# A change to a kernel

A Trainium2 kernel in raw Bass. Each change is traced through the code before it is run; then its result is given, and at the end why.

## The inputs

The reference program's inputs, by name, type and shape:

~~~text
x: float32 [6250, 256]
src: int32 [106250]
dst: int32 [106250]
edge_attr_64: float32 [106250, 64]
L0_gnn_W: float32 [256, 256]
L0_gnn_A: float32 [1, 576]
L1_gnn_W_in: float32 [256, 256]
L1_gnn_b_in: float32 [256]
L1_gnn_W_agg: float32 [3, 256, 256]
L1_gnn_W_self: float32 [3, 256, 256]
L1_gnn_b_hid: float32 [3, 256]
L1_gnn_W_out: float32 [256, 256]
L1_gnn_b_out: float32 [256]
L2_gnn_W_f: float32 [128, 256]
L2_gnn_W_b: float32 [128, 256]
L2_gnn_bias_param: float32 [256]
L3_gnn_W: float32 [256, 256]
~~~

## The kernel

This version passes the check below. Parts that the changes do not touch are left out, as marked.

~~~python
import concourse.bass as bass
from concourse import mybir
# ... lines 3 to 8 stand in the diff
AX = mybir.AxisListType
P = 128
N_NODES = 6250
N_EDGES = 106250
F = 256
E_DIM = 64
NT = -(-N_NODES // P)
NPAD = NT * P
LAST = N_NODES - (NT - 1) * P
J = 8
GE = P * J
NG = -(-N_EDGES // GE)
S = NG * J
EPAD = NG * GE
TAIL = N_EDGES - (NG - 1) * GE
PAD_NODE = NPAD - 1
BIG = 2.0 ** 126
H = F // 2
W0 = F + 4
C_ONE, C_SRC = F, F + 1
EPS = 1e-5
ALPHA = 0.2
def copy(eng, out, in_):
    return eng.tensor_scalar(out, in_, 1.0, None, ALU.mult)
def row_on_all(row):
    return row.rearrange("(a n) -> a n", a=1).to_broadcast([P, row.shape[0]])
def is_int(t, least):
    return isinstance(t, int) and t >= least
class Chain:
    def __init__(self, eng, sem, base=0):
        self.eng, self.sem, self.base, self.n = eng, sem, base, 0
    def __call__(self, ins):
        self.n += 1
        ins.then_inc(self.sem, 1)
        self.eng.wait_ge(self.sem, self.base + self.n)
class Kernel:
    def __init__(self, nc, ctx, ins, out):
        self.nc, self.ctx, self.ins, self.out = nc, ctx, ins, out
        self.scopes = {}
        sb, dram = self.sb, self.dram
        self.rec_by_dst = dram("rec_by_dst", [EPAD, 2], I32)
        self.rec_by_src = dram("rec_by_src", [EPAD, 2], I32)
        self.key_row = dram("key_row", [EPAD], I32)
# ... lines 52 to 55 left out
        self.bounds = sb("bounds", [1, 2, 2, NG], I32)
        self.ident = sb("ident", [P, P], FP32)
        self.ones = sb("ones", [P, P], FP32)
        self.before = sb("before", [P, P], FP32)
        self.col = sb("col", [P, P], FP32)
        self.node_id = sb("node_id", [P, NT], FP32)
        self.tile_no = sb("tile_no", [P, NT], FP32)
        self.neg_base = sb("neg_base", [P, NT], FP32)
    def sb(self, name, shape, dt):
        return self.ctx.enter_context(self.nc.sbuf_tensor(name, shape, dt))
    def ps(self, name, shape, dt):
        return self.ctx.enter_context(self.nc.psum_tensor(name, shape, dt))
    def sem(self, scope, name):
        if scope not in self.scopes:
            self.scopes[scope] = handles = []
            scope.callback(self.nc.all_engine_barrier)
            scope.callback(self.nc.clear_and_free_semaphores, handles)
        self.scopes[scope].append(self.nc.alloc_semaphore(name))
        return self.scopes[scope][-1]
    def dram(self, name, shape, dt):
        return self.nc.dram_tensor(name, shape, dt, kind="Internal").ap()
    def constants(self):
        nc = self.nc
        with ExitStack() as c:
            filled = self.sem(c, "filled")
            made = self.sem(c, "made")
            ids_made = self.sem(c, "ids_made")
            cast = self.sem(c, "cast")
            iot = c.enter_context(nc.sbuf_tensor("iot", [P, P], I32))
            iob = c.enter_context(nc.sbuf_tensor("iob", [P, NT], I32))
            ion = c.enter_context(nc.sbuf_tensor("ion", [P, NT], I32))
            block = c.enter_context(nc.Block())
            @block.gpsimd
            def _(pool):
                pool.memset(self.ident[:, :], 0.0).then_inc(filled, 1)
                pool.memset(self.ones[:, :], 1.0).then_inc(filled, 1)
                pool.memset(self.before[:, :], 1.0).then_inc(filled, 1)
                pool.iota(iot[:, :], pattern=[[1, P]], base=0, channel_multiplier=0).then_inc(ids_made, 1)
                pool.iota(iob[:, :], pattern=[[-P, NT]], base=0, channel_multiplier=0).then_inc(ids_made, 1)
                pool.iota(ion[:, :], pattern=[[P, NT]], base=0, channel_multiplier=1).then_inc(ids_made, 1)
                pool.wait_ge(filled, 3)
                pool.affine_select(out=self.ident[:, :], in_=self.ident[:, :], compare_op=ALU.not_equal, fill=1.0,
                                   base=0, pattern=[[-1, P]], channel_multiplier=1).then_inc(made, 1)
                pool.affine_select(out=self.before[:, :], in_=self.before[:, :], compare_op=ALU.is_gt, fill=0.0,
                                   base=0, pattern=[[1, P]], channel_multiplier=-1).then_inc(made, 1)
                pool.wait_ge(made, 2)
            @block.vector
            def _(dve):
                dve.wait_ge(ids_made, 3)
                dve.tensor_copy(self.col[:, :], iot[:, :]).then_inc(cast, 1)
                dve.tensor_copy(self.neg_base[:, :], iob[:, :]).then_inc(cast, 1)
                dve.tensor_copy(self.node_id[:, :], ion[:, :]).then_inc(cast, 1)
                dve.tensor_copy(self.tile_no[:, :], iot[:, 0:NT]).then_inc(cast, 1)
                dve.wait_ge(cast, 4)
    def edges(self):
        nc = self.nc
        src, dst = self.ins["src"], self.ins["dst"]
        attr = self.ins["edge_attr_64"]
        attr_full = attr[0:(NG - 1) * GE, :].rearrange("(g p j) d -> g p (j d)", p=P, j=J)
# ... lines 115 to 145 stand in the diff
            def _(sp):
                sp.wait_ge(padded, 1)
                for w, a in enumerate((src, dst)):
                    sp.dma_start(ids[:, w, 0:NG - 1, :],
                                 a[0:first].rearrange("(g p j) -> p g j", p=P, j=J)).then_inc(loaded, 16)
                    sp.dma_start(ids[0:whole, w, NG - 1, :],
                                 a[first:first + whole * J].rearrange("(p j) -> p j", j=J)).then_inc(loaded, 16)
# ... lines 153 to 185 stand in the diff
                step = Chain(dve, steps)
                step(dve.tensor_scalar(tile_i[:, :], ids[:, 0, :, :].rearrange("p g j -> p (g j)"),
# ... lines 188 to 196 stand in the diff
                step(dve.tensor_copy(total[:, :], pc[:, 1, 0:NT]))
                step(dve.tensor_tensor_scan(upto[:, :], ones_s[:, 0:NT], total[:, :], 0.0, ALU.mult, ALU.add))
# ... lines 199 to 233 stand in the diff
        with ExitStack() as c:
            def sb(name, shape, dt):
                return c.enter_context(nc.sbuf_tensor(f"{name}{order}", shape, dt))
            def sem(name):
                return self.sem(c, f"{name}{order}")
            rec = sb("rg_rec", [P, NG, J, 2], I32)
            key = sb("rg_key", [P, NG, J], FP32)
            ext = sb("rg_ext", [P, 2, NG], FP32)
            ext_i = sb("rg_exti", [1, 2, NG], I32)
            ext_t = sb("rg_extt", [NG, 2], FP32)
            pT = c.enter_context(nc.psum_tensor(f"rg_pT{order}", [P, 2, P], FP32))
            pR = c.enter_context(nc.psum_tensor(f"rg_pR{order}", [1, 2, P], FP32))
            got, steps, turned, found = sem("rg_got"), sem("rg_steps"), sem("rg_turned"), sem("rg_found")
            block = c.enter_context(nc.Block())
            @block.sync
            def _(sp):
                sp.dma_start(rec[:, :, :, :].rearrange("p g j c -> p g (j c)"),
                             rec_dram.rearrange("(g p j) c -> p g (j c)", p=P, j=J)).then_inc(got, 16)
            @block.vector
            def _(dve):
                step = Chain(dve, steps)
                dve.wait_ge(got, 16)
                step(dve.tensor_copy(key[:, :, :], rec[:, :, :, 1 - order]))
                step(dve.tensor_reduce(ext[:, 0, :], key[:, :, :], AX.X, ALU.min))
                step(dve.tensor_reduce(ext[:, 1, :], key[:, :, :], AX.X, ALU.max))
                dve.wait_ge(turned, 1)
                step(dve.tensor_reduce(ext_t[:, 0:1], pT[0:NG, 0, :], AX.X, ALU.min))
                step(dve.tensor_reduce(ext_t[:, 1:2], pT[0:NG, 1, :], AX.X, ALU.max))
                step(dve.tensor_scalar(ext_t[:, 1:2], ext_t[:, 1:2], float(P), None, ALU.add))
                dve.wait_ge(turned, 2)
                step(dve.tensor_copy(ext_i[:, :, :], pR[:, :, 0:NG]))
                shift = P.bit_length() - 1
                dve.tensor_scalar(self.bounds[0:1, order, :, :], ext_i[:, :, :], shift, None,
                                  ALU.logical_shift_right).then_inc(found, 1)
                dve.wait_ge(found, 1)
            @block.tensor
            def _(pe):
                pe.wait_ge(steps, 3)
                nc.tensor.transpose(pT[0:NG, 0, :], ext[:, 0, :], self.ident[:, :])
                nc.tensor.transpose(pT[0:NG, 1, :], ext[:, 1, :], self.ident[:, :]).then_inc(turned, 1)
                pe.wait_ge(steps, 6)
                nc.tensor.transpose(pR[:, 0, 0:NG], ext_t[:, 0:1], self.ident[0:NG, 0:NG])
                nc.tensor.transpose(pR[:, 1, 0:NG], ext_t[:, 1:2], self.ident[0:NG, 0:NG]).then_inc(turned, 1)
    def tiles_of_group(self, eng, order, g):
        return (eng.value_load(self.bounds[0:1, order, 0, bass.ds(g, 1)], min_val=0, max_val=NT - 1),
                eng.value_load(self.bounds[0:1, order, 1, bass.ds(g, 1)], min_val=1, max_val=NT))
    def aggregate(self, name, order, table, width, acc, at, zero, count=None):
# ... lines 281 to 283 left out
        R, GS = 4, 2
        SL, LAG = 4, 2
        tw = table.shape[1]
        with ExitStack() as c:
            def sb(nm, shape, dt):
                return c.enter_context(nc.sbuf_tensor(f"{name}_{nm}", shape, dt))
            def sem(nm):
                return self.sem(c, f"{name}_{nm}")
            rec = sb("rec", [P, R, J, 2], I32)
# ... lines 293 to 296 left out
            sums = c.enter_context(nc.psum_tensor(f"{name}_sums", [P, SL * 512], FP32))
            if count is not None:
                members = c.enter_context(nc.psum_tensor(f"{name}_members", [P, SL * 512], FP32))
# ... lines 300 to 304 left out
            hot_ready, sums_ready, steps, zeroed, added = sem("hot_ready"), sem("sums_ready"), sem("steps"), sem("zeroed"), sem("added")
            block = c.enter_context(nc.Block())
            n_zeroed = 2 + (1 if zero else 0) + (2 if count is not None else 0)
            @block.sync
            def _(sp):
                with sp.Fori(0, NG // R) as i:
                    for s in range(R):
                        sp.wait_ge(rec_free, i * R + (s + 1))
                        sp.wait_ge(rec_used, i * R + (s + 1))
                        sp.dma_start(rec[:, s, :, :].rearrange("p j c -> p (j c)"),
                                     recs[bass.ds(i * R + s, 1), :, :].rearrange("g p x -> (g p) x")).then_inc(rec_in[s], 16)
            @block.gpsimd
            def _(pool):
                with pool.Fori(0, NG // R) as i:
                    for s in range(R):
                        q = s % GS
                        pool.wait_ge(rec_in[s], i * 16 + 16)
                        pool.wait_ge(rows_free, i * R + (s + 1))
                        pool.sem_inc(pool_turns, 1)
                        for j in range(J):
                            pool.indirect_dma_start(
                                out=rows[:, q, j, :], out_offset=None, in_=table,
                                in_offset=bass.IndirectOffsetOnAxis(ap=rec[:, s, j, order:order + 1], axis=0),
                            ).then_inc(rows_in[q][j], 16)
            @block.vector
            def _(dve):
                dve.memset(one[:, :], 1.0).then_inc(zeroed, 1)
                dve.memset(sums[:, (SL - LAG) * 512:SL * 512], 0.0).then_inc(zeroed, 1)
                if zero:
                    dve.memset(acc[:, :, at:at + width], 0.0).then_inc(zeroed, 1)
# ... lines 335 to 338 left out
                dve.sem_inc(rec_free, R)
                dve.sem_inc(added, LAG)
                dve.sem_inc(hot_ready, 1)
# ... lines 342 to 350 left out
                def add_old(n, sl, b):
                    cell = acc[:, bass.ds(b, 1), at:at + width].rearrange("p a w -> p (a w)")
                    dve.wait_ge(added, n + LAG)
                    if count is not None:
                        many = count[:, bass.ds(b, 1)]
                        dve.tensor_tensor(many, many, members[:, bass.ds(sl * 512, 1)], ALU.add).then_inc(steps, 1)
                    dve.tensor_tensor(cell, cell, sums[:, bass.ds(sl * 512, width)], ALU.add).then_inc(added, 1)
                K = 2 if count is not None else 1
                with dve.Fori(0, NG // R) as i:
                    for s in range(R):
                        dve.wait_ge(rec_in[s], i * 16 + 16)
                        lo, hi = self.tiles_of_group(dve, order, i * R + s)
                        with dve.Fori(lo, hi) as b:
# ... lines 364 to 368 left out
                            dve.tensor_scalar(krel[:, :], rec[:, s, :, 1 - order], self.neg_base[:, bass.ds(b, 1)],
                                              None, ALU.add).then_inc(steps, 1)
                            dve.wait_ge(steps, n * K + 1)
                            dve.tensor_tensor(hot[:, bass.ds(sl * J, J), :], self.col[:, None, :].to_broadcast([P, J, P]),
                                              krel[:, :, None].to_broadcast([P, J, P]), ALU.is_equal).then_inc(hot_ready, 1)
# ... lines 374 to 382 left out
                        dve.sem_inc(rec_free, 1)
                for r in tiles:
# ... lines 385 to 388 left out
                    if count is not None:
                        dve.sem_inc(steps, 1)
# ... lines 391 to 396 left out
                if count is not None:
                    dve.wait_ge(steps, n * K)
                dve.sem_inc(rec_free, 1)
            @block.tensor
            def _(pe):
                pe.wait_ge(zeroed, n_zeroed)
                pe.sem_inc(rows_free, GS)
                pe.sem_inc(rec_used, R)
                pe.sem_inc(sums_ready, LAG)
# ... lines 406 to 409 left out
                with pe.Fori(0, NG // R) as i:
                    for s in range(R):
                        q = s % GS
                        lo, hi = self.tiles_of_group(pe, order, i * R + s)
                        with pe.Fori(lo, hi) as b:
# ... lines 415 to 418 left out
                            out = sums[:, bass.ds(sl * 512, width)]
                            for j in range(J):
                                pe.wait_ge(rows_in[q][j], (i * (R // GS) + (s // GS + 1)) * 16)
                                hot_j = hot[:, bass.ds(sl * J + j, 1), :].rearrange("p a n -> p (a n)")
                                for part in range(3):
                                    last = nc.tensor.matmul(out, hot_j, rows[:, q, j, part * width:(part + 1) * width],
                                                            start=(j == 0 and part == 0), stop=(j == J - 1 and part == 2))
                                if count is not None:
                                    last = nc.tensor.matmul(members[:, bass.ds(sl * 512, 1)], hot_j, one[:, :],
                                                            start=(j == 0), stop=(j == J - 1))
                            last.then_inc(sums_ready, 1)
# ... lines 430 to 432 left out
                        pe.sem_inc(rows_free, 1)
                        pe.sem_inc(rec_used, 1)
    def attention(self, acc, a_dst, degree):
        nc = self.nc
        table, rec_all, place, logit_e = self.tab_z, self.rec, self.place, self.logit_e
        recs = self.rec_by_dst.rearrange("(g p j) c -> g p (j c)", p=P, j=J)
        R, GS = 4, 2
        with ExitStack() as c:
            def sb(nm, shape, dt):
                return c.enter_context(nc.sbuf_tensor(f"at_{nm}", shape, dt))
            def ps(nm, shape):
                return c.enter_context(nc.psum_tensor(f"at_{nm}", shape, FP32))
            def sem(nm):
                return self.sem(c, f"at_{nm}")
            rec = sb("rec", [P, R, J, 2], I32)
            keys = sb("keys", [P, GS, GE], I32)
            rows = sb("rows", [P, GS, J, W0], FP32)
            moved = sb("moved", [P, GS, J, 2], I32)
            target = sb("target", [P, GS, J], I32)
# ... lines 452 to 466 left out
            keep = sb("keep", [P, 1], FP32)
# ... lines 468 to 478 left out
            copied, zeroed, steps, u_ready, ub_ready = sem("copied"), sem("zeroed"), sem("steps"), sem("u_ready"), sem("ub_ready")
            pen_ready, logit_ready, m_ready, fell_ready = sem("pen_ready"), sem("logit_ready"), sem("m_ready"), sem("fell_ready")
# ... lines 481 to 483 left out
            block = c.enter_context(nc.Block())
# ... lines 485 to 488 left out
            def _(sp):
                with sp.Fori(0, NG // R) as i:
                    for s in range(R):
                        q = s % GS
                        sp.wait_ge(rec_free, i * R + (s + 1))
                        sp.dma_start(rec[:, s, :, :].rearrange("p j c -> p (j c)"),
                                     recs[bass.ds(i * R + s, 1), :, :].rearrange("g p x -> (g p) x")).then_inc(rec_in[s], 16)
                        sp.wait_ge(keys_free, i * R + (s + 1))
                        sp.dma_start(keys[:, q, :],
                                     self.key_row.rearrange("(g e) -> g e", e=GE)[bass.ds(i * R + s, 1), :]
                                     .to_broadcast([P, GE])).then_inc(keys_in[q], 16)
            @block.gpsimd
            def _(pool):
                def scatter(g, q, reused):
                    if reused is not None:
                        pool.wait_ge(sent[q], reused)
                    pool.tensor_copy(moved[:, q, :, :], rec_all[:, bass.ds(g, 1), :, :].rearrange("p g j c -> p (g j) c")
                                     ).then_inc(copied, 1)
                    pool.tensor_copy(target[:, q, :], place[:, bass.ds(g * J, J)]).then_inc(copied, 1)
                    pool.wait_ge(copied, g * 2 + 2)
                    pool.sem_inc(pool_turns, 1)
# ... lines 510 to 514 left out
                def gather(g, s, q, rec_at):
                    pool.wait_ge(rec_in[s], rec_at)
                    pool.wait_ge(rows_free, g + 1)
                    pool.sem_inc(pool_turns, 1)
# ... lines 519 to 526 left out
                with pool.Fori(1, NG // R) as i:
# ... lines 528 to 533 left out
            def _(dve):
# ... lines 535 to 541 left out
                dve.sem_inc(rec_free, R)
                dve.sem_inc(keys_free, GS)
                dve.sem_inc(logit_ready, 1)
                dve.sem_inc(leaky_ready, 1)
                dve.sem_inc(added, 1)
# ... lines 547 to 552 left out
                def add_last(sl, b):
                    cell = acc[:, bass.ds(b, 1), 0:F].rearrange("p a w -> p (a w)")
                    return dve.scalar_tensor_tensor(cell, cell, keep_old[:, :], sums[:, bass.ds((1 - sl) * 512, F)],
                                                    ALU.mult, ALU.add)
                with dve.Fori(0, NG // R) as i:
                    for s in range(R):
# ... lines 559 to 562 left out
                        dve.tensor_tensor(u[:, :], rows[:, q, :, C_SRC],
                                          logit_e[:, bass.ds(g, 1), :].rearrange("p g j -> p (g j)"), ALU.add).then_inc(u_ready, 1)
                        dve.wait_ge(u_ready, g + 1)
                        dve.wait_ge(keys_in[q], (i * (R // GS) + (s // GS + 1)) * 16)
                        lo, hi = limits(dve, g)
                        with dve.Fori(lo, hi) as b:
# ... lines 569 to 574 left out
                            dve.wait_ge(logit_ready, n + 1)
                            dve.tensor_scalar(pen[:, :, :], keys[:, q, :].rearrange("p (e j) -> p j e", j=J),
                                              self.node_id[:, at_b], -BIG, ALU.not_equal, ALU.mult).then_inc(pen_ready, 1)
# ... lines 578 to 580 left out
                            dve.sem_inc(dve_turns, 1)
                            dve.tensor_tensor_reduce(out=logit[:, :, :], in0=u_on_nodes[:, :, :], in1=pen[:, :, :], scale=1.0,
                                                     scalar=-BIG, op0=ALU.add, op1=ALU.max,
                                                     accum_out=tmax[:, :]).then_inc(logit_ready, 1)
                            dve.wait_ge(logit_ready, n + 2)
# ... lines 586 to 588 left out
                            dve.tensor_scalar(mneg[:, :], mnew[:, :], -1.0, None, ALU.mult).then_inc(m_ready, 1)
# ... lines 590 to 594 left out
                            dve.scalar_tensor_tensor(leaky[:, :, :], shifted[:, :, :], ALPHA, shifted[:, :, :],
                                                     ALU.mult, ALU.max).then_inc(leaky_ready, 1)
                            dve.wait_ge(sums_ready, n + 1)
                            add_last(sl, b_last).then_inc(added, 1)
                            for half in range(2):
                                dve.wait_ge(turned, n * 2 + half + 1)
# ... lines 601 to 613 left out
                        dve.sem_inc(rec_free, 1)
                        dve.sem_inc(keys_free, 1)
# ... lines 616 to 621 left out
                dve.sem_inc(dve_turns, 1)
            @block.scalar
            def _(act):
                act.sem_inc(shifted_ready, 1)
                act.sem_inc(w_ready, 1)
                act.sem_inc(counted, 1)
                npair = act.alloc_register("at_act_pairs")
                act.reg_mov(npair, 0)
                with act.Fori(0, NG) as g:
                    lo, hi = limits(act, g)
                    with act.Fori(lo, hi) as b:
                        n = act.snap(npair)
                        act.wait_ge(logit_ready, n + 2)
# ... lines 635 to 642 left out
                        act.activation(keep[:, :], fell[:, :], ACT.Exp).then_inc(keep_ready, 1)
# ... lines 644 to 648 left out
            def _(pe):
                pe.wait_ge(zeroed, 6)
                pe.sem_inc(rows_free, GS)
                pe.sem_inc(sums_ready, 1)
# ... lines 653 to 656 left out
                with pe.Fori(0, NG // R) as i:
                    for s in range(R):
                        q = s % GS
                        g = i * R + s
                        lo, hi = limits(pe, g)
                        pe.wait_ge(rows_in[q], (i * (R // GS) + (s // GS + 1)) * (16 * J))
                        pe.wait_ge(u_ready, g + 1)
                        for j in range(J):
                            last = nc.tensor.transpose(u_on_nodes[:, j, :], u[:, j:j + 1].to_broadcast([P, P]), self.ident[:, :])
                        last.then_inc(ub_ready, 1)
                        with pe.Fori(lo, hi) as b:
# ... lines 668 to 670 left out
                            for j in range(J):
                                last = nc.tensor.transpose(w_turned[:, j, :], w[:, j, :], self.ident[:, :])
# ... lines 673 to 675 left out
                            for j in range(J):
                                if j % (J // 2) == 0:
                                    pe.wait_ge(w_e_ready, n * 2 + (j // (J // 2) + 1))
                                last = nc.tensor.matmul(sums[:, bass.ds(sl * 512, F)], w_e[:, j, :], rows[:, q, j, 0:F],
# ... lines 680 to 685 left out
    def product(self, name, terms, vectors, finish, finish_steps, prepare=None, prepare_steps=0, bufs=(), stores=()):
        nc = self.nc
        nk = len(terms)
        with ExitStack() as c:
            def sb(nm, shape, dt):
                return c.enter_context(nc.sbuf_tensor(f"{name}_{nm}", shape, dt))
            def sem(nm):
                return self.sem(c, f"{name}_{nm}")
# ... lines 694 to 706 left out
            pT = c.enter_context(nc.psum_tensor(f"{name}_pT", [P, 2, 4, P], FP32))
            pY = c.enter_context(nc.psum_tensor(f"{name}_pY", [P, 2, 512], FP32))
            loaded, prepared, fetched, turned, xT_ready = sem("loaded"), sem("prepared"), sem("fetched"), sem("turned"), sem("xT_ready")
# ... lines 710 to 721 left out
            def _(sp):
                for dst, src in loads:
                    sp.dma_start(dst, src).then_inc(loaded, 16)
                def body(t, s, used):
                    sp.wait_ge(finished, t + 1)
                    for rows, part in stores:
                        sp.dma_start(rows.rearrange("(b p) f -> b p f", p=P)[bass.ds(t, 1), :, :]
                                     .rearrange("b p f -> (b p) f"), part(buf, s)).then_inc(stored[s], 16)
                if stores:
                    over_tiles(sp, body)
                    for s in range(2):
                        sp.wait_ge(stored[s], 16 * len(stores) * ((NT + 1 - s) // 2))
# ... lines 734 to 756 left out
            def _(act):
                def fetch(t, s):
                    if prepare:
                        act.wait_ge(prepared, t + 1)
                    for k, (a, _) in enumerate(terms):
                        act.activation(xin[:, s, k, :], tile(a, t)[:, 0:F], ACT.Copy).then_inc(fetched, 1)
                fetch(0, 0)
                fetch(1, 1)
                def body(t, s, used):
                    act.wait_ge(turned, t + 1)
                    act.activation(xT[:, s, :, :], pT[:, s, 0:2 * nk, :], ACT.Copy).then_inc(xT_ready, 1)
                    if not is_int(t, NT - 2):
                        fetch(t + 2, s)
                over_tiles(act, body)
            @block.tensor
            def _(pe):
                def turn(t, s):
                    pe.wait_ge(fetched, (t + 1) * nk)
                    for k in range(nk):
                        for h in range(2):
                            last = nc.tensor.transpose(pT[:, s, 2 * k + h, :], xin[:, s, k, h * P:(h + 1) * P],
                                                       self.ident[:, :])
                    last.then_inc(turned, 1)
                def body(t, s, used):
# ... lines 781 to 785 left out
                    for k in range(nk):
                        for h in range(2):
                            last = nc.tensor.matmul(pY[:, s, 0:F], xT[:, s, 2 * k + h, :], weights[k][:, h, :],
# ... lines 789 to 794 left out
    def statistics(self, name, combine, steps_of_tile, setup=None, setup_steps=0, vectors=()):
        nc = self.nc
        with ExitStack() as c:
            def sem(nm):
                return self.sem(c, f"{name}_{nm}")
            vecs = [c.enter_context(nc.sbuf_tensor(f"{name}_v{k}", [P, v.shape[0]], FP32)) for k, v in enumerate(vectors)]
            ssteps, tsteps, loaded = sem("ssteps"), sem("tsteps"), sem("loaded")
            block = c.enter_context(nc.Block())
            @block.sync
            def _(sp):
                for dst, v in zip(vecs, vectors):
                    sp.dma_start(dst[:, :], row_on_all(v)).then_inc(loaded, 16)
            @block.vector
            def _(dve):
                if vectors:
                    dve.wait_ge(loaded, 16 * len(vectors))
                step = Chain(dve, ssteps)
                if setup:
                    setup(dve, step)
                with dve.Fori(0, NT) as t:
                    step = Chain(dve, tsteps, t * (steps_of_tile + 4))
                    combine(dve, step, t, vecs)
                    self.moments(dve, step, t)
                    assert step.n == steps_of_tile + 4
# ... lines 819 to 832 left out
            def _(dve):
                dve.tensor_scalar(var, var, EPS, None, ALU.add).then_inc(added, 1)
                dve.wait_ge(rooted, 1)
                dve.reciprocal(var, var).then_inc(inverted, 1)
                dve.wait_ge(inverted, 1)
            @block.scalar
            def _(act):
                act.wait_ge(added, 1)
                act.activation(var, var, ACT.Sqrt).then_inc(rooted, 1)
# ... lines 842 to 851 left out
    def load_nodes(self):
        nc = self.nc
        x, w_z, w_f, w_b = (self.ins[n] for n in ("x", "L0_gnn_W", "L2_gnn_W_f", "L2_gnn_W_b"))
        with ExitStack() as c:
            wr = c.enter_context(nc.sbuf_tensor("ln_w", [P, 4, F], FP32))
            pw = c.enter_context(nc.psum_tensor("ln_pw", [P, 4, 2, P], FP32))
            cleared, nodes_in, w_in, turned, kept = (self.sem(c, f"ln_{n}")
# ... lines 859 to 861 left out
            def _(sp):
                sp.dma_start(wr[:, 0:2, :], w_z.rearrange("(c m) k -> m c k", m=P)).then_inc(w_in, 16)
                sp.dma_start(wr[:, 2, :], w_f).then_inc(w_in, 16)
                sp.dma_start(wr[:, 3, :], w_b).then_inc(w_in, 16)
                sp.wait_ge(cleared, 1)
                sp.dma_start(self.x[:, 0:NT - 1, :], x[0:(NT - 1) * P, :].rearrange("(b p) f -> p b f", p=P)).then_inc(nodes_in, 16)
                sp.dma_start(self.x[0:LAST, NT - 1, :], x[(NT - 1) * P:N_NODES, :]).then_inc(nodes_in, 16)
                sp.wait_ge(nodes_in, 32)
            @block.vector
            def _(dve):
                dve.memset(self.x[:, NT - 1, :], 0.0).then_inc(cleared, 1)
                dve.wait_ge(turned, 1)
                for m in range(4):
                    dst = (self.w_z, self.w_fb)[m // 2]
                    dve.tensor_copy(dst[:, :, (m % 2) * P:(m % 2 + 1) * P], pw[:, m, :, :]).then_inc(kept, 1)
                dve.wait_ge(kept, 4)
            @block.tensor
            def _(pe):
                pe.wait_ge(w_in, 48)
                for m in range(4):
                    for h in range(2):
                        last = nc.tensor.transpose(pw[:, m, h, :], wr[:, m, h * P:(h + 1) * P], self.ident[:, :])
                last.then_inc(turned, 1)
    def degree_factors(self):
        nc = self.nc
        with ExitStack() as c:
            steps, rooted = (self.sem(c, f"df_{n}") for n in ("steps", "rooted"))
# ... lines 889 to 906 left out
            def _(act):
                act.wait_ge(steps, 4)
                for a in (self.r_in, self.r_out, safe):
                    act.activation(a[:, :], a[:, :], ACT.Sqrt).then_inc(rooted, 1)
    def finish_nodes(self):
        nc = self.nc
        CH = 7
        with ExitStack() as c:
            steps, stored = (self.sem(c, f"fn_{n}") for n in ("steps", "stored"))
            block = c.enter_context(nc.Block())
            @block.vector
            def _(dve):
                with dve.Fori(0, NT) as t:
                    step = Chain(dve, steps, t)
                    self.normalize(dve, step, t)
            @block.sync
            def _(sp):
                for b in range(0, NT - CH, CH):
                    sp.wait_ge(steps, b + CH)
                    sp.dma_start(self.out[b * P:(b + CH) * P, :].rearrange("(b p) f -> p b f", p=P),
                                 self.x[:, b:b + CH, :]).then_inc(stored, 16)
                b = NT - CH
                sp.wait_ge(steps, NT)
                sp.dma_start(self.out[b * P:(NT - 1) * P, :].rearrange("(b p) f -> p b f", p=P),
                             self.x[:, b:NT - 1, :]).then_inc(stored, 16)
                sp.dma_start(self.out[(NT - 1) * P:N_NODES, :], self.x[0:LAST, NT - 1, :]).then_inc(stored, 16)
                sp.wait_ge(stored, 16 * (NT // CH + 1))
def tile(a, t):
    return a[:, bass.ds(t, 1), :].rearrange("p b f -> p (b f)")
def build(nc, ins, out):
    with ExitStack() as ctx:
        k = Kernel(nc, ctx, ins, out)
        sb = k.sb
# ... lines 940 to 945 left out
        k.rest = sb("rest", [P, F], FP32)
# ... lines 947 to 957 left out
        with ExitStack() as c:
            def scoped(name, shape, dt):
                return c.enter_context(nc.sbuf_tensor(name, shape, dt))
# ... lines 961 to 1068 left out
~~~

## The check

Each version is built for the chip and then run in the instruction-level simulator with its race detector on. The run must end, and the outputs must be finite and agree with the reference within bounds. A version can fail by a data race, a semaphore race, a deadlock, NaN or inf, wrong values, a read of memory that it has not written, or a refusal by the build. The simulator fills memory that was never written with NaN and refuses most reads of bytes that still belong to an earlier tile.

## Change 1, to the kernel above

~~~diff
--- before.py
+++ after.py
@@ -3,6 +3,7 @@
 from contextlib import ExitStack
 FP32 = mybir.dt.float32
 I32 = mybir.dt.int32
+U8 = mybir.dt.uint8
 BF16 = mybir.dt.bfloat16
 ALU = mybir.AluOpType
 ACT = mybir.ActivationFunctionType
@@ -115,31 +116,38 @@
         first = (NG - 1) * GE
         whole, rest = TAIL // J, TAIL % J
         rec, place, logit_e = self.rec, self.place, self.logit_e
+        ATS = 4
+        assert (NG - 4) % ATS == 0 and J * E_DIM == 4 * P
         with ExitStack() as c:
             def sb(name, shape, dt):
                 return c.enter_context(nc.sbuf_tensor(name, shape, dt))
             def sem(name):
                 return self.sem(c, name)
             ids = sb("ids", [P, 2, NG, J], I32)
-            tile_i = sb("tile_i", [P, S], I32)
+            tile_i = place
             tile_f = sb("tile_f", [P, S], FP32)
-            is_b = sb("is_b", [P, S], FP32)
+            is_b = sb("is_b", [P, NT, S], U8)
             run = sb("run", [P, S], FP32)
-            here = sb("here", [P, S], FP32)
+            here = sb("here", [P, 2, S], FP32)
             place_f = sb("place_f", [P, S], FP32)
             ones_s = sb("ones_s", [P, S], FP32)
             counts = sb("counts", [P, NT], FP32)
             total = sb("total", [P, NT], FP32)
             upto = sb("upto", [P, NT], FP32)
             start = sb("start", [P, NT], FP32)
-            a_e = sb("a_e", [P, E_DIM], FP32)
-            at = sb("at", [P, 2, J, E_DIM], FP32)
-            prod = sb("prod", [P, J, E_DIM], FP32)
+            a_e = sb("a_e", [P, 2], FP32)
+            at = sb("at", [P, ATS, J, E_DIM], FP32)
+            at_last = sb("at_last", [P, J, E_DIM], FP32)
+            at_T = sb("at_T", [P, 2, J // 2, P], FP32)
             pc = c.enter_context(nc.psum_tensor("pc", [P, 2, 256], FP32))
+            p_at = c.enter_context(nc.psum_tensor("p_at", [P, 2, J // 2, P], FP32))
+            p_logit = c.enter_context(nc.psum_tensor("p_logit", [P, 2, 512], FP32))
             padded, packed, stored = sem("padded"), sem("packed"), sem("stored")
-            loaded, consts, summed = sem("loaded"), sem("consts"), sem("summed")
-            attr_in = [sem(f"attr_in{q}") for q in range(2)]
-            attr_free, steps, tile_steps, attr_steps = sem("attr_free"), sem("steps"), sem("tile_steps"), sem("attr_steps")
+            loaded, consts, summed, cleared = sem("loaded"), sem("consts"), sem("summed"), sem("cleared")
+            attr_in = [sem(f"attr_in{q}") for q in range(ATS)]
+            last_in, attr_free, steps, tile_steps = sem("last_in"), sem("attr_free"), sem("steps"), sem("tile_steps")
+            at_T_ready, logit_ready, logit_out = sem("at_T_ready"), sem("logit_ready"), sem("logit_out")
+            here_ready, placed, scanned = sem("here_ready"), sem("placed"), sem("scanned")
             block = c.enter_context(nc.Block())
             n_loads = 2 * (3 if rest else 2)
             @block.sync
@@ -153,33 +161,35 @@
                     if rest:
                         sp.dma_start(ids[whole:whole + 1, w, NG - 1, 0:rest],
                                      a[first + whole * J:N_EDGES].rearrange("(p j) -> p j", p=1)).then_inc(loaded, 16)
-                sp.dma_start(a_e[:, :], row_on_all(self.ins["L0_gnn_A"][0, 2 * F:2 * F + E_DIM])).then_inc(consts, 16)
+                sp.wait_ge(cleared, 2)
+                for k in range(2):
+                    sp.dma_start(a_e[k * E_DIM:(k + 1) * E_DIM, k:k + 1],
+                                 self.ins["L0_gnn_A"][0, 2 * F:2 * F + E_DIM].rearrange("(d a) -> d a", a=1)
+                                 ).then_inc(consts, 16)
+                sp.dma_start(at_last[0:whole, :, :],
+                             attr[first:first + whole * J, :].rearrange("(p j) d -> p j d", j=J)).then_inc(last_in, 16)
+                if rest:
+                    sp.dma_start(at_last[whole:whole + 1, 0:rest, :],
+                                 attr[first + whole * J:N_EDGES, :].rearrange("(p j) d -> p j d", p=1)
+                                 ).then_inc(last_in, 16)
                 sp.wait_ge(packed, 2)
                 sp.dma_start(self.rec_by_dst.rearrange("(g p j) c -> p g (j c)", p=P, j=J),
                              rec[:, :, :, :].rearrange("p g j c -> p g (j c)")).then_inc(stored, 16)
                 sp.wait_ge(loaded, 16 * n_loads)
                 sp.dma_start(self.key_row.rearrange("(g p j) -> p g j", p=P, j=J), ids[:, 1, :, :]).then_inc(stored, 16)
-                with sp.Fori(0, (NG - 2) // 2) as i:
-                    for q in range(2):
-                        sp.wait_ge(attr_free, i * 2 + (q + 1))
-                        sp.dma_start(at[:, q, :, :].rearrange("p j d -> p (j d)"),
-                                     attr_full[bass.ds(i * 2 + q, 1), :, :].rearrange("g p x -> (g p) x")
-                                     ).then_inc(attr_in[q], 16)
-                sp.wait_ge(attr_free, NG - 1)
-                sp.dma_start(at[:, 0, :, :].rearrange("p j d -> p (j d)"), attr_full[NG - 2, :, :]).then_inc(attr_in[0], 16)
-                sp.wait_ge(attr_free, NG)
-                sp.wait_ge(padded, 2)
-                sp.dma_start(at[0:whole, 1, :, :],
-                             attr[first:first + whole * J, :].rearrange("(p j) d -> p j d", j=J)).then_inc(attr_in[1], 16)
-                if rest:
-                    sp.dma_start(at[whole:whole + 1, 1, 0:rest, :],
-                                 attr[first + whole * J:N_EDGES, :].rearrange("(p j) d -> p j d", p=1)
-                                 ).then_inc(attr_in[1], 16)
+                def load(g, q):
+                    sp.wait_ge(attr_free, g + 1)
+                    sp.dma_start(at[:, q, :, :].rearrange("p j d -> p (j d)"),
+                                 attr_full[bass.ds(g, 1), :, :].rearrange("g p x -> (g p) x")).then_inc(attr_in[q], 16)
+                with sp.Fori(0, (NG - 4) // ATS) as i:
+                    for q in range(ATS):
+                        load(i * ATS + q, q)
+                for g in range(NG - 4, NG - 1):
+                    load(g, g % ATS)
                 sp.wait_ge(stored, 32)
             @block.vector
             def _(dve):
                 dve.memset(ids[:, :, NG - 1, :], PAD_NODE).then_inc(padded, 1)
-                dve.sem_inc(attr_free, 2)
                 dve.wait_ge(loaded, 16 * n_loads)
                 for w in range(2):
                     dve.tensor_copy(rec[:, :, :, w], ids[:, w, :, :]).then_inc(packed, 1)
@@ -188,9 +198,9 @@
                                        P.bit_length() - 1, None, ALU.logical_shift_right))
                 step(dve.tensor_copy(tile_f[:, :], tile_i[:, :]))
                 step(dve.memset(ones_s[:, :], 1.0))
-                step(dve.memset(place_f[:, :], 0.0))
                 with dve.Fori(0, NT) as b:
-                    dve.tensor_scalar(is_b[:, :], tile_f[:, :], self.tile_no[:, bass.ds(b, 1)], 0.0,
+                    dve.tensor_scalar(is_b[:, bass.ds(b, 1), :].rearrange("p b s -> p (b s)"), tile_f[:, :],
+                                      self.tile_no[:, bass.ds(b, 1)], 0.0,
                                       ALU.is_equal, ALU.add, accum_out=counts[:, bass.ds(b, 1)]).then_inc(tile_steps, 1)
                     dve.wait_ge(tile_steps, b + 1)
                 dve.wait_ge(summed, 1)
@@ -199,35 +209,101 @@
                 step(dve.tensor_tensor(start[:, :], upto[:, :], total[:, :], ALU.subtract))
                 step(dve.tensor_tensor(start[:, :], start[:, :], pc[:, 0, 0:NT], ALU.add))
                 step(dve.tensor_scalar(start[:, :], start[:, :], 1.0, None, ALU.subtract))
-                with dve.Fori(0, NT) as b:
-                    tstep = Chain(dve, tile_steps, b * 4 + NT)
-                    tile_no = self.tile_no[:, bass.ds(b, 1)]
-                    tstep(dve.tensor_scalar(is_b[:, :], tile_f[:, :], tile_no, None, ALU.is_equal))
-                    tstep(dve.tensor_tensor_scan(run[:, :], ones_s[:, :], is_b[:, :], start[:, bass.ds(b, 1)],
-                                                 ALU.mult, ALU.add))
-                    tstep(dve.tensor_tensor(here[:, :], is_b[:, :], run[:, :], ALU.mult))
-                    tstep(dve.tensor_tensor(place_f[:, :], place_f[:, :], here[:, :], ALU.add))
+                def places(b, s, scans):
+                    dve.tensor_tensor_scan(run[:, :], ones_s[:, :],
+                                           is_b[:, bass.ds(b, 1), :].rearrange("p b s -> p (b s)"), start[:, bass.ds(b, 1)],
+                                           ALU.mult, ALU.add).then_inc(scanned, 1)
+                    dve.wait_ge(scanned, scans)
+                    dve.wait_ge(placed, b + 1)
+                    dve.scalar_tensor_tensor(here[:, s, :], tile_f[:, :], self.tile_no[:, bass.ds(b, 1)], run[:, :],
+                                             ALU.is_equal, ALU.mult).then_inc(here_ready, 1)
+                    dve.wait_ge(here_ready, scans)
+                with dve.Fori(0, NT // 2) as i:
+                    for s in range(2):
+                        places(i * 2 + s, s, i * 2 + (s + 1))
+                for b in range(NT // 2 * 2, NT):
+                    places(b, b % 2, b + 1)
+                dve.wait_ge(placed, NT + 3)
                 step(dve.tensor_copy(place[:, :], place_f[:, :]))
-                dve.wait_ge(consts, 16)
-                def logits(g, q, wait, base):
-                    dve.wait_ge(attr_in[q], wait)
-                    astep = Chain(dve, attr_steps, base)
-                    astep(dve.tensor_tensor(prod[:, :, :], at[:, q, :, :],
-                                            a_e[:, None, :].to_broadcast([P, J, E_DIM]), ALU.mult))
-                    dve.sem_inc(attr_free, 1)
-                    astep(dve.tensor_reduce(logit_e[:, bass.ds(g, 1), :].rearrange("p g j -> p (g j)"),
-                                            prod[:, :, :], AX.X, ALU.add))
-                with dve.Fori(0, (NG - 2) // 2) as i:
-                    for q in range(2):
-                        logits(i * 2 + q, q, i * 16 + 16, (i * 2 + q) * 2)
-                logits(NG - 2, 0, 16 * (NG // 2), 2 * (NG - 2))
-                dve.memset(at[:, 1, :, :], 0.0).then_inc(padded, 1)
-                logits(NG - 1, 1, 16 * ((NG - 2) // 2 + (2 if rest else 1)), 2 * (NG - 1))
+            @block.gpsimd
+            def _(pool):
+                pool.memset(a_e[:, :], 0.0).then_inc(cleared, 1)
+                pool.memset(at_last[:, :, :], 0.0).then_inc(cleared, 1)
+                pool.memset(place_f[:, :], 0.0).then_inc(placed, 1)
+                pool.sem_inc(placed, 2)
+                pool.wait_ge(placed, 3)
+                def add(b, s):
+                    pool.wait_ge(here_ready, b + 1)
+                    pool.tensor_tensor(place_f[:, :], place_f[:, :], here[:, s, :], ALU.add).then_inc(placed, 1)
+                    pool.wait_ge(placed, b + 4)
+                with pool.Fori(0, NT // 2) as i:
+                    for s in range(2):
+                        add(i * 2 + s, s)
+                for b in range(NT // 2 * 2, NT):
+                    add(b, b % 2)
+            @block.scalar
+            def _(act):
+                act.sem_inc(at_T_ready, 2)
+                act.sem_inc(logit_out, 2)
+                def fetch(g, q):
+                    act.wait_ge(attr_free, g + (ATS + 1))
+                    act.wait_ge(logit_ready, g + 1)
+                    act.activation(at_T[:, q, :, :], p_at[:, q, :, :], ACT.Copy).then_inc(at_T_ready, 1)
+                def keep(g, q):
+                    act.wait_ge(logit_ready, g + 3)
+                    act.activation(logit_e[:, bass.ds(g, 1), :].rearrange("p g j -> p (g j)"), p_logit[:, q, 0:J],
+                                   ACT.Copy).then_inc(logit_out, 1)
+                fetch(0, 0)
+                with act.Fori(0, (NG - 4) // ATS) as i:
+                    for q in range(ATS):
+                        fetch(i * ATS + (q + 1), (q + 1) % 2)
+                        keep(i * ATS + q, q % 2)
+                for g in range(NG - 4, NG):
+                    if g < NG - 1:
+                        fetch(g + 1, (g + 1) % 2)
+                    keep(g, g % 2)
             @block.tensor
             def _(pe):
-                pe.wait_ge(tile_steps, NT)
-                nc.tensor.matmul(pc[:, 0, 0:NT], self.before[:, :], counts[:, :], start=True, stop=True)
-                nc.tensor.matmul(pc[:, 1, 0:NT], self.ones[:, :], counts[:, :], start=True, stop=True).then_inc(summed, 1)
+                pe.wait_ge(consts, 32)
+                pe.sem_inc(attr_free, ATS)
+                pe.sem_inc(logit_ready, 2)
+                def turn(g, q, attributes):
+                    pe.wait_ge(at_T_ready, g + 1)
+                    for k in range(J // 2):
+                        last = nc.tensor.transpose(p_at[:, q, k, :],
+                                                   attributes[:, 2 * k:2 * k + 2, :].rearrange("p j d -> p (j d)"),
+                                                   self.ident[:, :])
+                    last.then_inc(attr_free, 1)
+                def dot(g, q):
+                    pe.wait_ge(at_T_ready, g + 3)
+                    pe.wait_ge(logit_out, g + 1)
+                    for k in range(J // 2):
+                        last = nc.tensor.matmul(p_logit[:, q, 2 * k:2 * k + 2], at_T[:, q, k, :], a_e[:, :],
+                                                start=True, stop=True)
+                    last.then_inc(logit_ready, 1)
+                pe.wait_ge(attr_in[0], 16)
+                turn(0, 0, at[:, 0])
+                half = (NG - 4) // ATS // 2
+                for lo, hi in ((0, half), (half, (NG - 4) // ATS)):
+                    with pe.Fori(lo, hi) as i:
+                        for q in range(ATS):
+                            r = (q + 1) % ATS
+                            pe.wait_ge(attr_in[r], i * 16 + 16 * (1 + (q + 1) // ATS))
+                            turn(i * ATS + (q + 1), (q + 1) % 2, at[:, r])
+                            dot(i * ATS + q, q % 2)
+                    if lo == 0:
+                        pe.wait_ge(tile_steps, NT)
+                        nc.tensor.matmul(pc[:, 0, 0:NT], self.before[:, :], counts[:, :], start=True, stop=True)
+                        nc.tensor.matmul(pc[:, 1, 0:NT], self.ones[:, :], counts[:, :],
+                                         start=True, stop=True).then_inc(summed, 1)
+                for g in range(NG - 4, NG):
+                    if g < NG - 2:
+                        pe.wait_ge(attr_in[(g + 1) % ATS], 16 * ((g + 1) // ATS + 1))
+                        turn(g + 1, (g + 1) % 2, at[:, (g + 1) % ATS])
+                    elif g == NG - 2:
+                        pe.wait_ge(last_in, 16 * (2 if rest else 1))
+                        turn(g + 1, (g + 1) % 2, at_last)
+                    dot(g, g % 2)
     def ranges(self, order):
         nc = self.nc
         rec_dram = (self.rec_by_dst, self.rec_by_src)[order]
~~~

### Trace

1. The hunks in order.
 - Imports: adds `U8`.
 - Buffers: `tile_i` becomes an alias of `place`. `is_b` becomes [P, NT, S] U8 and `here` gets two slots. `a_e` is [P, 2], `at` has 4 slots, and `at_last` and `at_T` are new. PSUM gains `p_at` and `p_logit`. Semaphores `cleared`, `last_in`, `at_T_ready`, `logit_ready`, `logit_out`, `here_ready`, `placed` and `scanned` are new; `attr_steps` goes.
 - SP: loads two columns of `a_e`, loads `at_last`, and runs a 4-slot attribute ring.
 - DVE: the `place_f` memset goes, `is_b` is kept per tile, `places` replaces the four-step loop, and the logits code goes.
 - Pool (new): clears and adds into `place_f`.
 - ACT (new): `fetch` and `keep`.
 - PE: `turn`, `dot`, with the `pc` matmuls placed midway.

2. Constants: NT = 49, NG = 104, S = 832, TAIL = 778, `whole` = 97, `rest` = 2. The asserts hold: 100 % 4 = 0 and 8*64 = 512 = 4*128. The main loops make 25 trips and `half` = 12.

3. Is each load into `at` ordered after its old reader? PE adds 4 to `attr_free`, and each `turn` adds 1. Load g waits for g+1. Load 4 into slot 0 therefore needs 5, so `turn(0)` is done; load 102 into slot 2 needs 103, so `turn(98)` is done. This closes on `sp.wait_ge(attr_free, g + 1)`.

4. Do the PE waits on `attr_in` name the right load? At i=0, q=3 the wait is slot 0 at 32, the second load there, group 4. At i=24, q=3 it is 416 = 26*16, group 100, which the first tail load supplies. The tail waits for groups 101 and 102 are 16*26 on slots 1 and 2. Group 103 waits for `last_in` at 32, and two DMAs give 32. The next load of a slot is issued only after the transpose that waited for the earlier one, so partial DMA increments cannot mix. The counts agree.

5. Is `p_at` safe between PE and ACT? `fetch(g)` waits for `attr_free` at g+5 = 4+(g+1), so `turn(g)` has finished. `turn(g)` waits for `at_T_ready` at g+1 = 2+(g-1), so `fetch(g-2)` has finished. Each slot is 4*128*4 = 2048 bytes, one bank, and `pc` is also 2048 bytes; the two slots do not share a bank. Closed.

6. Is `at_T` safe? `fetch(g)` also waits for `logit_ready` at g+1 = 2+(g-1), so `dot(g-2)` is done. `dot(g)` waits for `at_T_ready` at g+3, so `fetch(g)` is done. For `p_logit`, `dot(g)` waits for `logit_out` at g+1, so `keep(g-2)` is done, and `keep(g)` waits for `logit_ready` at g+3, so `dot(g)` is done. Each `p_logit` slot is one 2 KiB bank. Closed.

7. Can the three engines lock? PE does `turn(0)`, then `turn(1)`, `dot(0)`, while ACT does `fetch(0)`, `fetch(1)`, `keep(0)`. `turn(2)` needs `fetch(0)` and `dot(0)` needs `fetch(0)`, both earlier in ACT order. Midway PE waits for `tile_steps` 49, which DVE raises with no wait on PE. SP reaches the loads after `packed` and `loaded`, which do not wait for PE. No cycle.

8. Are the dot products right? Transposing two edge columns puts parity and dimension on the 128 partitions. `a_e` holds the vector in rows 0-63 of column 0 and rows 64-127 of column 1, zeros elsewhere. The output [P, 2] is the two logits. Pool clears `a_e` and `at_last` before SP passes `sp.wait_ge(cleared, 2)`, and PE waits for `consts` at 32. The `start=True` matmuls touch disjoint columns and nothing accumulates over them; the Trainium skill's PSUM page says such a start clears bits, not data.

9. Is the `place` alias safe? `tile_i` is read into `tile_f` through `step`, long before `place` is written at the end. The dtype of `self.place` stands on lines left out, though `target`, an I32 buffer, is copied from it. `is_b` as U8 holds 0 or 1; VectorE computes in FP32, so the scan can take it. Pool's add has all operands in SBUF. SBUF grows by about 40 KB for `is_b`, and the total cannot be formed from the printed lines.

10. `places` on DVE. `run` has one buffer: the scan waits for `scanned`, the product waits for `here_ready`, and only then does the next scan write. That closes for `run`.

11. Is `here[:, s, :]` free before it is rewritten? Pool's increments of `placed` are the memset (1), `pool.sem_inc(placed, 2)`, then 1 per add, so after k adds `placed` = 3 + k. This agrees with Pool's `pool.wait_ge(placed, b + 4)` and with `dve.wait_ge(placed, NT + 3)`. DVE waits `dve.wait_ge(placed, b + 1)` before writing slot b % 2. For b=2 the value is 3, which holds before any add. Slot 0 is then still the input of `add(0)`, whose end brings `placed` to 4. For b=20 the wait is 21, that is 18 adds (0 to 17), while slot 0 needs `add(18)`, at 22. For b=48 the wait is 49, that is 46 adds (0 to 45), while `add(46)` must be done. Every reuse is one short.

12. Does something else order the two? Between `add(0)` and the write for b=2, DVE waits only for `scanned` and `here_ready`, both raised by DVE itself. Pool's wait for `here_ready` orders DVE before Pool, not the reverse. Pool and DVE are separate engines which, by the Trainium skill's architecture page, synchronize only through semaphores. The read of `here[:, 0, :]` by Pool and the write by DVE are unordered. At most one add that the reuse needs can lag, but that one reads the same slot.

13. Remaining places. The memset's increment and the following `sem_inc` are not separated by a wait, so DVE's early waits at 1 and 2 can be met by either; these waits guard only first uses of fresh slots, so no data depends on them. Pool waits for 3 before the first add, so `place_f` is cleared. The last `keep` has no following wait on ACT; what the block's end drains is not printed, so nothing rests on it.

14. Weighing: the attribute pipeline on SP, PE and ACT closes at every wait. The fault met first is the `here` ring, where `dve.wait_ge(placed, b + 1)` ignores that the memset also counts in `placed`. From b=2 on, DVE's write of a slot is unordered with Pool's add that still reads it. Timing may often let the add finish first, but the order is absent, and a race detector would be expected to report it. The weaker second candidate is a semaphore race on the early `placed` values. The forecast is a data race on `here`.

Verdict before the run: it fails with a data race (chance of passing: 6 in 100).

### Result

The version failed with a semaphore race.

~~~text
SemaphoreRace: DVE (I-288) waits for semaphore $120 placed >= 1, which can be met by Pool (I-321) (incremented it to 1) and also by Pool (I-322) (incremented it to 3): on hardware the wait may pass after either.
~~~

## Trying a fix

Step 13 found it: I-288 is DVE's `b + 1` wait at b = 0, I-321 the `place_f` memset, I-322 `pool.sem_inc(placed, 2)`, unordered. The repair must order those increments, raise the DVE wait for step 11's short ring, and cover the last `keep`, also unawaited in step 13.

~~~diff
--- before.py
+++ after.py
@@ -215,5 +215,5 @@
                                            ALU.mult, ALU.add).then_inc(scanned, 1)
                     dve.wait_ge(scanned, scans)
-                    dve.wait_ge(placed, b + 1)
+                    dve.wait_ge(placed, b + 2)
                     dve.scalar_tensor_tensor(here[:, s, :], tile_f[:, :], self.tile_no[:, bass.ds(b, 1)], run[:, :],
                                              ALU.is_equal, ALU.mult).then_inc(here_ready, 1)
@@ -231,4 +231,5 @@
                 pool.memset(at_last[:, :, :], 0.0).then_inc(cleared, 1)
                 pool.memset(place_f[:, :], 0.0).then_inc(placed, 1)
+                pool.wait_ge(placed, 1)
                 pool.sem_inc(placed, 2)
                 pool.wait_ge(placed, 3)
@@ -263,4 +264,5 @@
                         fetch(g + 1, (g + 1) % 2)
                     keep(g, g % 2)
+                act.wait_ge(logit_out, NG + 2)
             @block.tensor
             def _(pe):
~~~

`placed` now goes 1, 3, then 4 + k after add k, each step ordered. DVE waits for 2 and 3 on fresh slots and for 4 at b = 2, exactly `add(0)`; b = 48 needs 50, `add(46)`. No cycle arises, since that add needs only an earlier product. `logit_out` ends at NG + 2. No buffer grows. The remaining risk is a fault the first stop hid, such as the U8 scan input or the space total. Chance of passing: 85 in 100.

The patched version passed the check.

The run confirms that ordering the `placed` increments and waiting for `b + 2` passes the check; it was not run on a chip. The patch cures both faults and keeps two slots of `here`. "The repair must ... cover the last `keep`" is too strong: no message names it, and step 13 left the block's end open. The closing ACT wait, which no run tested alone, may be more order than needed. "The repair must order those increments" is too strong as well: by the count, waiting for `b + 2` leaves no DVE wait at 1, and its first wait, at 2, always needs the `sem_inc`. Pool's new wait alone would also remove the reported race, but it would leave the ring short. Neither line was run without the other.

## Why change 1 failed

The deciding rule: an increment that a wait did not count races with it when the wait can also be met with it in place of one that it counted, and it is ordered neither after the wait nor after the increments that the wait counted. Here the wait at 1 counts the memset's increment, and the `sem_inc` is ordered after neither. The Trainium skill's PSUM page adds that a sequencer instruction waits only for dispatch, so the `sem_inc` need not follow the memset's completion. Before the change, DVE alone cleared `place_f` and added into it, each step followed by its own wait.

On a chip the reported wait is harmless in itself, since slot 0 is unused at b=0. The short ring could let DVE overwrite `here` while Pool reads it; whether the timing reaches that was not run.

The trace in hindsight. Step 13 held the cause and closed it: "these waits guard only first uses of fresh slots, so no data depends on them". It assumed a wait with two possible sources matters only if data hangs on it. It also took the wait at 2 for ambiguous, but the memset adds only 1, so that wait always needs the `sem_inc`; of the two, only the wait at 1 can be met by either increment. The check itself lists a semaphore race as a failure, and the printed memset, `sem_inc` and b=0 wait show it before any run.

Step 14 then ranked this "weaker second candidate" below the data race and called the `here` ring "met first". The ambiguous wait occurs at b=0, while the ring is first short at b=2, so the order was reversed.

Steps 11 and 12 stand on recount. That fault is real by the code, though no message names it. The patched version does not have it, as its wait for `b + 2` needs one add more at each reuse.

To carry over. When a semaphore for slot credits also counts an initial clear, list every increment that can satisfy each early wait as well as recounting the credits; an increment that the wait does not count fails this check if the wait can also be met with it in place of one that it counted and it is ordered neither after the wait nor after the increments that the wait counted, even if the wait protects a slot not yet used. Unordered increments that the wait needs all of are safe.
